# A change to a kernel

A Trainium2 kernel in raw Bass. Each change is traced through the code before it is run; then its result is given, and at the end why.

## The inputs

From the reference program:

~~~python
kernel_name = 'mk_decoder_preln_d2_seqx_r4_38a69a'
~~~

The reference program's inputs, by name, type and shape:

~~~text
x: float32 [8, 256, 256]
ctx_768: float32 [8, 256, 192]
L0_attn_Wq: float32 [4, 256, 256]
L0_attn_bq: float32 [4, 256]
L0_attn_Wk: float32 [4, 256, 256]
L0_attn_bk: float32 [4, 256]
L0_attn_Wv: float32 [4, 256, 256]
L0_attn_bv: float32 [4, 256]
L0_attn_Wo: float32 [4, 256, 256]
L0_attn_bo: float32 [4, 256]
L0_attn_W1: float32 [4, 256, 1024]
L0_attn_b1: float32 [4, 1024]
L0_attn_W2: float32 [4, 1024, 256]
L0_attn_b2: float32 [4, 256]
L0_attn_g1: float32 [4, 256]
L0_attn_be1: float32 [4, 256]
L0_attn_g2: float32 [4, 256]
L0_attn_be2: float32 [4, 256]
L0_attn_gf: float32 [256]
L0_attn_bef: float32 [256]
L0_xattn_Wv: float32 [128, 256]
L0_xattn_bv: float32 [128]
L0_xattn_Wt: float32 [128, 192]
L0_xattn_bt: float32 [128]
L0_ffn_gate_w: float32 [256, 8]
L0_ffn_w0: float32 [256, 256]
L0_ffn_b0: float32 [256]
L0_ffn_w1: float32 [256, 256]
L0_ffn_b1: float32 [256]
L1_attn_in_proj_w: float32 [1024, 256]
L1_attn_in_proj_b: float32 [1024]
L1_attn_conv_w: float32 [512, 1, 4]
L1_attn_conv_b: float32 [512]
L1_attn_x_proj_w: float32 [96, 512]
L1_attn_dt_proj_w: float32 [512, 64]
L1_attn_dt_proj_b: float32 [512]
L1_attn_out_proj_w: float32 [256, 512]
L1_attn_out_proj_b: float32 [256]
L1_attn_A_log: float32 [512, 16]
L1_attn_D: float32 [512]
L1_xattn_Wq: float32 [256, 512]
L1_xattn_Wk: float32 [192, 512]
L1_xattn_Wv: float32 [192, 512]
L1_xattn_Wo: float32 [512, 256]
L1_xattn_bo: float32 [256]
L1_ffn_Wr: float32 [256, 8]
L1_ffn_br: float32 [8]
L1_ffn_W1: float32 [8, 256, 1024]
L1_ffn_b1: float32 [8, 1024]
L1_ffn_W2: float32 [8, 1024, 256]
L1_ffn_b2: float32 [8, 256]
~~~

## The kernel

This version passes the check below. Parts that the changes do not touch are left out, as marked.

~~~python
import numpy as np
import concourse.bass as bass
from concourse import mybir
from contextlib import ExitStack
F32 = mybir.dt.float32
I32 = mybir.dt.int32
ALU = mybir.AluOpType
ACT = mybir.ActivationFunctionType
AX = mybir.AxisListType.X
P = 128
B, S, D = 8, 256, 256
N = B * S
NT = N // P
KC = D // P
PAIRS = B // 2
TT = 4
W = TT * P
L, H, HD, FF = 4, 16, 16, 1024
FM = FF // P
VA = HD + 1
LN_EPS, ATT_EPS = 1e-5, 1e-6
HX, CT, E0 = 128, 192, 8
DI, NS, DTR, KCONV = 512, 16, 64, 4
IC = DI // P
NG = 4
QH, QD = 8, 64
QI = QH * QD
QC = QI // P
NE, EF, CAP = 8, 1024, N * 2 // 8
SIM_EPS = 1e-8
DECAY_TOP = 1.0 - 2.0 ** -24
DECAY_HALF = -2.0 ** -16
DECAY_GRID = 384.0
SCALE = QD ** -0.5
ATTN_STEPS, FFN_STEPS = 9, 12
DVE_STEPS, ACT_STEPS = 116, 2
C_ID, C_TRI, C_STRICT, C_ONES, C_BD = 0, 128, 256, 384, 512
C_EVEN = C_BD + KC * H * VA
C_ODD, C_MHALF, C_SLOT = C_EVEN + 1, C_EVEN + 2, C_EVEN + 6
C_ALL = C_SLOT + 8
def shape_constants():
    c = np.zeros((P, C_ALL), np.float32)
    i = np.arange(P)
    c[:, C_ID:C_ID + P] = np.eye(P)
    c[:, C_TRI:C_TRI + P] = i[None, :] >= i[:, None]
    c[:, C_STRICT:C_STRICT + P] = i[None, :] > i[:, None]
    c[:, C_ONES:C_ONES + P] = 1.0
    for m in range(KC):
        head = (m * P + i) // HD
        same = head[:, None] == (np.arange(H * VA) // VA)[None, :]
        c[:, C_BD + m * H * VA:C_BD + (m + 1) * H * VA] = same
    c[:, C_EVEN] = (i // HD) % 2 == 0
    c[:, C_ODD] = (i // HD) % 2 == 1
    c[:, C_MHALF:C_MHALF + 4] = -0.5
    c[:, C_SLOT:C_SLOT + 8] = 512.0 * np.arange(8)
    return c
class Steps:
    def __init__(self, eng, sem):
        self.eng, self.sem, self.base, self.n = eng, sem, 0, 0
    def loop(self, it, per):
        self.enter()
        self.per = per
        self.at(it * per)
    def enter(self):
        self.start = self.base + self.n
    def at(self, done):
        self.base, self.n = self.start + done, 0
    def end_loop(self, times):
        assert self.n == self.per, (self.n, self.per)
        self.base, self.n = self.start + times * self.per, 0
    def after(self, ins):
        self.n += 1
        ins.then_inc(self.sem, 1)
        self.eng.wait_ge(self.sem, self.base + self.n)
    def apart(self, ins):
        self.n += 1
        ins.then_inc(self.sem, 1)
        hold(self.eng, self.sem, self.base + self.n)
def hold(eng, sem, value):
    eng.wait_ge(sem, value)
    eng.sem_inc(HELD[0], 1)
HELD = [None]
def attention_and_ffn(eng, body):
    body(0, (0, 0), None)
    with eng.Fori(0, L - 1) as l:
        with eng.Fori(0, PAIRS - 1) as p:
            body(l * PAIRS + p + 1, (l, p + 1), (l, p))
        body(l * PAIRS + PAIRS, (l + 1, 0), (l, PAIRS - 1))
    with eng.Fori(0, PAIRS - 1) as p:
        body((L - 1) * PAIRS + p + 1, (L - 1, p + 1), (L - 1, p))
    body(L * PAIRS, None, (L - 1, PAIRS - 1))
class Arena:
    def __init__(self, tile, at):
        self.tile, self.at, self.top = tile, at, at
    def __call__(self, *shape, rows=P):
        n = int(np.prod(shape))
        part = self.tile[0:rows, self.at:self.at + n]
        self.at += n
        if len(shape) == 2:
            part = part.rearrange("p (a b) -> p a b", a=shape[0])
        elif len(shape) == 3:
            part = part.rearrange("p (a b c) -> p a b c", a=shape[0], b=shape[1])
        return part
def decoder(nc, t, out):
    ctx = ExitStack()
    def sem(name):
        return ctx.enter_context(nc.semaphore(name))
    ts = bass.ts
    ARENA = 51 * 1024
    arena = ctx.enter_context(nc.sbuf_tensor("arena", [P, ARENA], F32))
    keep = Arena(arena, 0)
    xst = keep(NT, D)
    hst = keep(NT, D)
    const = keep(C_ALL)
    stats, mv, ve, rstd = keep(TT, 6), keep(TT, 2), keep(TT), keep(TT)
    lgall = keep(NT, 8)
    vecs = keep(7, D)
    ident, tri = const[:, C_ID:C_ID + P], const[:, C_TRI:C_TRI + P]
    strict, ones = const[:, C_STRICT:C_STRICT + P], const[:, C_ONES:C_ONES + P]
    mhalf, slot0 = const[:, C_MHALF:C_MHALF + TT], const[:, C_SLOT:C_SLOT + 8]
    def head_mask(m):
        return const[:, C_BD + m * H * VA:C_BD + (m + 1) * H * VA]
    PHASE = keep.at
    a = Arena(arena, PHASE)
    wq, wk, wv, wo = a(KC, D), a(KC, D), a(KC, D), a(KC, D)
    w1, w2 = a(KC, FF), a(FM, D)
    qkb, qkb1 = a(2 * KC), a(2 * KC)
    b1 = a(FM)
    hbuf, hT = a(TT, D), a(KC, W)
    expq = a(2 * KC, W)
    qf, kf, kE, kO = a(KC, W), a(KC, W), a(KC, W), a(KC, W)
    vaug, ktok = a(TT, H, VA), a(2, D)
    kvm = a(2, KC, H * VA)
    scm = a(8, TT, P)
    den = a(TT, H)
    att, attT = a(TT, D), a(KC, W)
    xb, r1, y, yb = a(TT, D), a(TT, D), a(TT, D), a(TT, D)
    yT, gT = a(KC, W), a(FM, W)
    zero = a(2048)
    assert a.at <= ARENA, a.at
    a = Arena(arena, PHASE)
    w_sv, w_st = a(KC, HX), a(2, HX)
    w_gate, w_pair = a(KC, E0), a(KC, 2 * D)
    w_in, w_xp, w_dt, w_out = a(KC, 2 * DI), a(IC, DTR + 2 * NS), a(DI, rows=DTR), a(IC, D)
    w_q, w_k, w_v, w_o = a(KC, QI), a(2, QI), a(2, QI), a(QC, D)
    w_r = a(KC, NE)
    cols = a(2 + 2 * IC + IC * KCONV + 3 * IC)
    sim_b, in_b = cols[:, 0:2], cols[:, 2:2 + 2 * IC]
    cw = cols[:, 10:10 + IC * KCONV].rearrange("p (c k) -> p c k", c=IC)
    conv_b, dt_b, skip = cols[:, 26:30], cols[:, 30:34], cols[:, 34:38]
    rows2 = a(4 * D + 2 * D + NE)
# ... lines 152 to 156 left out
    STAGE = a.at
# ... lines 158 to 179 left out
    picked, before, rank = a(NT, NE), a(NT, NE), a(NT, NE)
# ... lines 181 to 190 left out
    rows_to = nc.dram_tensor("rows_to_experts", (NE * CAP, D), F32, kind="Internal").ap()
    rows_back = nc.dram_tensor("rows_from_experts", (NE * CAP, D), F32, kind="Internal").ap()
    pa = [ctx.enter_context(nc.psum_tensor(f"pa{i}", [P, 512], F32)) for i in range(4)]
    pt = [ctx.enter_context(nc.psum_tensor(f"pt{i}", [P, 512], F32)) for i in range(2)]
    po = [ctx.enter_context(nc.psum_tensor(f"po{i}", [P, 512], F32)) for i in range(2)]
    const_in, x_in = sem("const_in"), [sem(f"x_in{p}") for p in range(PAIRS)]
    qkv_w_in, wo_in, w1_in, w2_in = sem("qkv_w_in"), sem("wo_in"), sem("w1_in"), sem("w2_in")
    bvo_in, ln1_in, ln2_in = sem("bvo_in"), sem("ln1_in"), sem("ln2_in")
    dve_step, pool_step, act_step = sem("dve_step"), sem("pool_step"), sem("act_step")
    var_ready, rstd_ready = sem("var_ready"), sem("rstd_ready")
    h_ready, hbuf_ready, xb_ready = sem("h_ready"), sem("hbuf_ready"), sem("xb_ready")
    tr_done, tr_out = sem("tr_done"), sem("tr_out")
    ytr_done, ytr_out = sem("ytr_done"), sem("ytr_out")
    qk_done, min_ready, exp_ready = sem("qk_done"), sem("min_ready"), sem("exp_ready")
    qf_ready, kf_ready, keo_ready = sem("qf_ready"), sem("kf_ready"), sem("keo_ready")
    v_done, vaug_ready = sem("v_done"), sem("vaug_ready")
    kv_done, kvm_ready = sem("kv_done"), sem("kvm_ready")
    sc_done, scm_ready, av_done, att_ready = sem("sc_done"), sem("scm_ready"), sem("av_done"), sem("att_ready")
    wo_done, r1_ready, y_ready, yb_ready = sem("wo_done"), sem("r1_ready"), sem("y_ready"), sem("yb_ready")
    up_done, gelu_ready, down_done, down_out = sem("up_done"), sem("gelu_ready"), sem("down_done"), sem("down_out")
    zero_ready, zeroed = sem("zero_ready"), sem("zeroed")
    out_done = sem("out_done")
    w_in_2, ctx_in, a_exp, a_ready = sem("w_in_2"), sem("ctx_in"), sem("a_exp"), sem("a_ready")
    xn_ready, xc_ready, x_kept, xf_kept = sem("xn_ready"), sem("xc_ready"), sem("x_kept"), sem("xf_kept")
    tr2_done, tr2_out = sem("tr2_done"), sem("tr2_out")
    vt_done, vt_ready, nrm_done, nrm_ready, dots_done = (sem(n) for n in ("vt_done", "vt_ready", "nrm_done", "nrm_ready", "dots_done"))
    gate_done, gl_ready, ge_ready, pair_done, eb_ready, sil_ready = (
        sem(n) for n in ("gate_done", "gl_ready", "ge_ready", "pair_done", "eb_ready", "sil_ready"))
    in_done, in_out, conv_ready, xs_ready, xp_done, xp_out = (
        sem(n) for n in ("in_done", "in_out", "conv_ready", "xs_ready", "xp_done", "xp_out"))
    dtp_done, soft_ready, dt_ready, bc_done, bc_out = (sem(n) for n in ("dtp_done", "soft_ready", "dt_ready", "bc_done", "bc_out"))
    da_ready, scan_done, hc_ready, ysum_done, yg_ready, proj_done = (
        sem(n) for n in ("da_ready", "scan_done", "hc_ready", "ysum_done", "yg_ready", "proj_done"))
# ... lines 224 to 228 left out
        sem(n) for n in ("logits_ready", "sel_ready", "rank_done", "lt_ready", "gexp_ready", "places_ready"))
# ... lines 230 to 234 left out
    LAYERS_DONE = 2 * PAIRS * (L + 1)
    W2_IN = 16 * (9 + 6 + 4)
    GROUPS = 2 * PAIRS + 4 * L * PAIRS
    TR2, XN = 14, 5
    def row(i, n):
        return vecs[:, i, :].unsqueeze(1).broadcast_to([P, n, D])
    def two(tile, s):
        return tile[:, 2 * s:2 * s + 2, :]
    block = ctx.enter_context(nc.Block())
    @block.sync
    def _(sp):
        sp.dma_start(const, t["consts"]).then_inc(const_in, 16)
        for p in range(PAIRS):
            sp.dma_start(xst[:, TT * p:TT * p + TT, :],
                         t["x"][p * W:(p + 1) * W, :].rearrange("(t p) d -> p t d", p=P)).then_inc(x_in[p], 16)
        def layer_weights(l, first):
            def after(sem, per_pair):
                if not first:
                    sp.wait_ge(sem, l * PAIRS * per_pair)
            after(v_done, 2)
# ... lines 255 to 269 left out
            sp.dma_start(w2, t["L0_attn_W2"][l].rearrange("(m p) n -> p m n", p=P)).then_inc(w2_in, 16)
            if not first:
                sp.wait_ge(h_ready, 2 * PAIRS + 2 * l * PAIRS)
            sp.dma_start(vecs[:, V_B2:, :], t["rows"][l, V_B2:].partition_broadcast(P)).then_inc(ln2_in, 16)
        layer_weights(0, True)
        sp.wait_ge(zero_ready, 1)
        for q in range(4):
            sp.dma_start(rows_to.rearrange("(q p r) d -> q p (r d)", q=4, p=P)[q], zero).then_inc(zeroed, 16)
        with sp.Fori(1, L) as l:
            layer_weights(l, False)
# ... lines 280 to 294 left out
        def context(p):
            sp.dma_start(ctxT[:, 0, :], t["ctxT"][0:P, ts(p, W)]).then_inc(ctx_in, 16)
            sp.dma_start(ctxT[0:CT - P, 1, :], t["ctxT"][P:CT, ts(p, W)]).then_inc(ctx_in, 16)
# ... lines 298 to 326 left out
    def _(pool):
        step = Steps(pool, pool_step)
        def deviations(n, c, k):
            hold(pool, var_ready, n)
            step.apart(nc.gpsimd.tensor_scalar(ve[:, c:c + k], mv[:, c:c + k, 1], LN_EPS, None, ALU.add))
            nc.gpsimd.tensor_tensor(rstd[:, c:c + k], ve[:, c:c + k], mhalf[:, 0:k], ALU.pow).then_inc(rstd_ready, 1)
        nc.gpsimd.memset(zero, 0.0).then_inc(zero_ready, 1)
        hold(pool, const_in, 16)
        with pool.Fori(0, PAIRS) as p:
# ... lines 336 to 339 left out
        step.enter()
        def layer(n, attn, ffn):
            m = n - 1
            if attn:
# ... lines 344 to 369 left out
        with pool.Fori(0, PAIRS) as p:
# ... lines 371 to 378 left out
            step.end_loop(PAIRS)
        pool.wait_ge(zeroed, 16 * 4)
        pool.wait_ge(places_ready, 1)
        pool.wait_ge(xf_kept, PAIRS + 1)
        for i in range(NT):
            for k in range(2):
                nc.gpsimd.indirect_dma_start(
                    out=rows_to, out_offset=bass.IndirectOffsetOnAxis(ap=into[k][:, i:i + 1], axis=0), in_=hst[:, i, :], in_offset=None,
                    bounds_check=NE * CAP - 1, oob_is_err=False).then_inc(scattered, 16)
        with pool.Fori(0, NE // 2) as q:
# ... lines 389 to 393 left out
        for i in range(NT):
            for k in range(2):
                nc.gpsimd.indirect_dma_start(
                    out=back[:, 2 * i + k, :], out_offset=None, in_=rows_back,
                    in_offset=bass.IndirectOffsetOnAxis(ap=outof[k][:, i:i + 1], axis=0),
                    bounds_check=NE * CAP - 1, oob_is_err=False).then_inc(back_in[i // TT], 16)
    @block.scalar
    def _(act):
        def layer(n, attn, ffn):
            m = n - 1
            def evacuate(k, dst, src):
                act.wait_ge(tr_done, 6 * n + k + 1)
                nc.scalar.copy(dst, src).then_inc(tr_out, 1)
            if attn:
                for k in range(KC):
                    evacuate(k, hT[:, k, :], pt[k][:, :])
                for j in range(2 * KC):
                    act.wait_ge(min_ready, 4 * n + j + 1)
                    nc.scalar.activation(expq[:, j, :], expq[:, j, :], ACT.Exp).then_inc(exp_ready, 1)
            if ffn:
                for s in range(2):
                    act.wait_ge(ytr_done, 2 * m + s + 1)
                    nc.scalar.copy(yT[:, :, s * S:(s + 1) * S], pt[s][:, :].rearrange("p (k t) -> p k t", k=KC)).then_inc(ytr_out, 1)
                act.wait_ge(w1_in, 32 * ffn[0] + 32)
            for half in range(2):
                if ffn:
                    for i in range(FM // 2 * half, FM // 2 * (half + 1)):
                        act.wait_ge(up_done, FM * m + i + 1)
                        nc.scalar.activation(gT[:, i, :], pa[i % 4][:, :], ACT.Gelu, bias=b1[:, i:i + 1]).then_inc(gelu_ready, 1)
                if attn and half == 0:
                    for s in range(2):
                        evacuate(2 + s, ktok[:, s, :], pt[s][:, 0:D])
            if attn:
                for s in range(2):
                    evacuate(4 + s, attT[:, :, s * S:(s + 1) * S], pt[s][:, :].rearrange("p (k t) -> p k t", k=KC))
        attention_and_ffn(act, layer)
        a_ = nc.scalar.activation
        step = Steps(act, act_step)
        act.wait_ge(w_in_2, W2_IN)
        a_(acol, acol, ACT.Exp).then_inc(a_exp, 1)
        with act.Fori(0, PAIRS) as p:
            step.loop(p, ACT_STEPS)
            def input_transposed(k):
                for s in range(2):
                    act.wait_ge(tr2_done, TR2 * p + k + s + 1)
                    nc.scalar.copy(xnT[:, :, s * S:(s + 1) * S], pt[s][:, :].rearrange("p (k t) -> p k t", k=KC)).then_inc(tr2_out, 1)
            input_transposed(0)
            for i, (full, square) in enumerate(((vT, vsq), (tT, tsq))):
# ... lines 442 to 464 left out
            act.wait_ge(xp_done, 2 * p + 2)
            nc.scalar.copy(dtr, pa[0][0:DTR, :]).then_inc(xp_out, 1)
            nc.scalar.copy(bc, pa[1][0:2 * NS, :]).then_inc(xp_out, 1)
            for c in range(IC):
                act.wait_ge(dtp_done, IC * p + c + 1)
# ... lines 470 to 473 left out
            def row_spread(g, n):
                for which, (src, dst) in enumerate(((pt, Bs), (po, Cs))):
                    act.wait_ge(bc_done, 32 * p + 8 * g + 2 * n + which + 1)
                    if n == 0 and which == 0 and g >= 2:
                        act.wait_ge(hc_ready, 16 * p + 4 * (g - 1))
                    nc.scalar.copy(dst[g % 2][:, n, :], src[n % 2][:, :]).then_inc(bc_out, 1)
            act.wait_ge(soft_u_ready, p + 1)
            step.after(a_(soft_l, soft_d, ACT.Ln))
# ... lines 482 to 495 left out
            for r in range(12):
                act.wait_ge(qkv_done, 12 * p + r + 1)
                nc.scalar.copy((qT, kT, vv)[r // 4][:, r % 4, :], pa[r % 4][:, :]).then_inc(qkv_out, 1)
            for u in range(16 + 4):
                if u < 16:
# ... lines 501 to 507 left out
                    last.then_inc(pexp_ready, 1)
                if u >= 7 and (u - 7) % 4 == 0:
                    tile = (u - 7) // 4
                    act.wait_ge(tr2_done, TR2 * p + 8 + tile + 1)
                    nc.scalar.copy(at2T[tile % 2], pt[tile % 2][:, :].rearrange("p (k t) -> p k t", k=QC)).then_inc(tr2_out, 1)
            input_transposed(12)
            step.end_loop(PAIRS)
        act.wait_ge(lt_ready, 1)
        a_(gexp, gexp, ACT.Exp).then_inc(gexp_ready, 1)
        with act.Fori(0, NE // 2) as q:
            for j in range(2):
                for s in range(2):
                    act.wait_ge(tr3_done, 4 * q + 2 * j + s + 1)
                    nc.scalar.copy(xgT[:, :, s * S:(s + 1) * S], pt[s][:, :].rearrange("p (k t) -> p k t", k=KC)).then_inc(tr3_out, 1)
                act.wait_ge(we_in[j], 64 * q + 64)
                for m in range(EF // P):
# ... lines 524 to 526 left out
    def _(dve):
        step = Steps(dve, dve_step)
        v = nc.vector
        def normalise(n, c, src, dst):
            for i, one in enumerate(src):
                last = v.bn_stats(out=stats[:, c + i, :], in_=one)
            step.apart(last)
            for i in range(len(src)):
                last = v.bn_aggr(out=mv[:, c + i, :], in_=stats[:, c + i, :])
            last.then_inc(var_ready, 1)
            dve.wait_ge(rstd_ready, n)
            for i, one in enumerate(src):
                last = v.tensor_scalar(dst[i], one, mv[:, c + i, 0:1], rstd[:, c + i:c + i + 1], ALU.subtract, ALU.mult)
            return last
        last = v.memset(vaug, 1.0)
        step.after(last)
        dve.wait_ge(const_in, 16)
        for p in range(PAIRS):
            dve.wait_ge(x_in[p], 16)
        with dve.Fori(0, PAIRS) as p:
            step.loop(p, 2)
            for s in range(2):
                at = [bass.ds(p * TT + 2 * s + i, 1) for i in range(2)]
                normalise(2 * p + s + 1, 2 * s, [xst[:, j, :].rearrange("p a d -> p (a d)") for j in at],
                          [hst[:, j, :].rearrange("p a d -> p (a d)") for j in at]).then_inc(h_ready, 1)
            step.end_loop(PAIRS)
        step.enter()
        def layer(n, attn, ffn):
            m = n - 1
            step.at(n * ATTN_STEPS + m * FFN_STEPS if ffn else 0)
            def statistics(s, rows):
                for i in (2 * s, 2 * s + 1):
                    last = v.bn_stats(out=stats[:, i, :], in_=rows[:, i, :])
                step.apart(last)
                for i in (2 * s, 2 * s + 1):
                    last = v.bn_aggr(out=mv[:, i, :], in_=stats[:, i, :])
                last.then_inc(var_ready, 1)
            def scaled(group, s, rows, dst, gamma):
                dve.wait_ge(rstd_ready, 2 * PAIRS + 4 * m + group + 1)
                for i in (2 * s, 2 * s + 1):
                    last = v.tensor_scalar(dst[:, i, :], rows[:, i, :], mv[:, i, 0:1], rstd[:, i:i + 1], ALU.subtract, ALU.mult)
                step.after(last)
                step.after(v.tensor_tensor(two(dst, s), two(dst, s), row(gamma, 2), ALU.mult))
            if ffn:
                lf, pf = ffn
                dve.wait_ge(xb_ready, m + 1)
                for s in range(2):
# ... lines 574 to 583 left out
            if attn:
                la = attn[0]
                dve.wait_ge(qkv_w_in, 64 * la + 64)
                step.after(v.tensor_scalar(qkb1, qkb, 1.0, None, ALU.add))
                for j in range(2 * KC):
                    dve.wait_ge(qk_done, 4 * n + j + 1)
                    v.tensor_scalar(expq[:, j, :], pa[j][:, :], qkb[:, j:j + 1], 0.0, ALU.add, ALU.min).then_inc(min_ready, 1)
                for j in range(2 * KC):
                    dve.wait_ge(exp_ready, 4 * n + j + 1)
                    dst = (qf if j < KC else kf)[:, j % KC, :]
                    v.scalar_tensor_tensor(dst, pa[j][:, :], qkb1[:, j:j + 1], expq[:, j, :], ALU.add, ALU.max)\
                        .then_inc(qf_ready if j < KC else kf_ready, 1)
                dve.wait_ge(kf_ready, KC * n + KC)
                v.tensor_scalar(kE, kf, const[:, C_EVEN:C_EVEN + 1], None, ALU.mult).then_inc(keo_ready, 1)
                v.tensor_scalar(kO, kf, const[:, C_ODD:C_ODD + 1], None, ALU.mult).then_inc(keo_ready, 1)
                dve.wait_ge(bvo_in, 16 * la + 16)
                for s in range(2):
                    dve.wait_ge(v_done, 2 * n + s + 1)
                    for i in range(2):
                        last = v.tensor_tensor(vaug[:, 2 * s + i, :, 0:HD],
                                               po[s][:, ts(i, D)].rearrange("p (h e) -> p h e", h=H),
                                               vecs[:, V_BV, :].rearrange("p (h e) -> p h e", h=H), ALU.add)
                    last.then_inc(vaug_ready, 1)
                for i in range(2 * KC):
                    dve.wait_ge(kv_done, 4 * n + i + 1)
                    v.tensor_tensor(kvm[:, i // KC, i % KC, :], pa[i][:, 0:H * VA], head_mask(i % KC), ALU.mult)\
                        .then_inc(kvm_ready, 1)
            def mask_scores(tile):
                if tile >= 2:
                    dve.wait_ge(av_done, 4 * n + tile - 1)
                for g in range(4):
                    i = 4 * tile + g
                    dve.wait_ge(sc_done, 16 * n + i + 1)
                    v.tensor_tensor(scm[:, i % 8, :, :], pa[g][:, :].rearrange("p (h q) -> p h q", h=4),
                                    tri.unsqueeze(1).broadcast_to([P, 4, P]), ALU.mult).then_inc(scm_ready, 1)
            def divide(tile):
                dve.wait_ge(av_done, 4 * n + tile + 1)
                num = po[tile % 2][:, 0:H * VA].rearrange("p (h e) -> p h e", h=H)
                step.after(v.tensor_scalar(den[:, tile, :], num[:, :, HD], ATT_EPS, None, ALU.add))
                step.after(v.reciprocal(den[:, tile, :], den[:, tile, :]))
                v.tensor_tensor(att[:, tile, :].rearrange("p (h e) -> p h e", h=H), num[:, :, 0:HD],
                                den[:, tile, :].unsqueeze(2).broadcast_to([P, H, HD]), ALU.mult).then_inc(att_ready, 1)
            def ffn_residual(s):
                dve.wait_ge(down_done, 2 * m + s + 1)
                dve.wait_ge(yb_ready, 2 * m + s + 1)
                v.tensor_tensor(two(r1, s), po[s][:, :].rearrange("p (t d) -> p t d", t=2), two(yb, s), ALU.add).then_inc(down_out, 1)
                dve.wait_ge(down_out, 2 * m + s + 1)
                statistics(s, r1)
            def ffn_normalised(s):
                scaled(2 + s, s, r1, r1, V_G2)
                v.tensor_tensor(hst[:, bass.ds(pf * TT + 2 * s, 2), :], two(r1, s), row(V_BE2, 2), ALU.add).then_inc(h_ready, 1)
            if attn:
                mask_scores(0)
            if ffn:
                ffn_residual(0)
            if attn:
                mask_scores(1)
            if ffn:
                ffn_residual(1)
            if attn:
                divide(0)
                mask_scores(2)
                divide(1)
            if ffn:
                ffn_normalised(0)
            if attn:
                mask_scores(3)
                divide(2)
            if ffn:
                ffn_normalised(1)
            if attn:
                divide(3)
            assert step.n == (ATTN_STEPS if attn else 0) + (FFN_STEPS if ffn else 0)
        attention_and_ffn(dve, layer)
        step.at(L * PAIRS * (ATTN_STEPS + FFN_STEPS))
        dve.wait_ge(w_in_2, W2_IN)
        dve.wait_ge(a_exp, 1)
        dve.wait_ge(h_ready, LAYERS_DONE)
        v.tensor_scalar(acol, acol, -1.0, None, ALU.mult).then_inc(a_ready, 1)
        dve.wait_ge(a_ready, 1)
        with dve.Fori(0, PAIRS) as p:
            step.loop(p, DVE_STEPS)
            xct, xnt = [xc[:, i, :] for i in range(TT)], [xn[:, i, :] for i in range(TT)]
            def wide(r, n):
                return r.unsqueeze(1).broadcast_to([P, n, r.shape[1]])
            def normalised(k):
                normalise(GROUPS + 6 * p + k + 1, 0, xct, xnt).then_inc(xn_ready, 1)
# ... lines 671 to 693 left out
            for i in range(TT):
                dve.wait_ge(pair_done, TT * p + i + 1)
                v.tensor_tensor(eb[:, i, :], (po[0], pa[1], pa[2], pa[3])[i][:, :], r_pair, ALU.add).then_inc(eb_ready, 1)
            dve.wait_ge(ge_ready, p + 1)
            step.after(v.tensor_reduce(gsum, lg, AX, ALU.add))
# ... lines 699 to 727 left out
            dve.wait_ge(soft_e_ready, p + 1)
            v.tensor_scalar(soft_d, soft_e, 1.0, None, ALU.add).then_inc(soft_u_ready, 1)
            dve.wait_ge(soft_u_ready, p + 1)
            step.after(v.scalar_tensor_tensor(soft_e, soft_d, 1.0, soft_e, ALU.subtract, ALU.subtract))
# ... lines 732 to 762 left out
            for u in range(16 + 5):
                if u < 16:
                    dve.wait_ge(s2_done, 16 * p + u + 1)
                    step.after(v.tensor_reduce(mx[:, u % 4, :], pa[u % 2][:, :].rearrange("p (b j) -> p b j", b=2), AX, ALU.max))
                    v.tensor_scalar(nm[:, u % 4, :], mx[:, u % 4, :], -SCALE, None, ALU.mult).then_inc(nm_ready, 1)
                if 1 <= u < 17:
                    w = u - 1
# ... lines 770 to 779 left out
                if u >= 8 and (u - 8) % 4 == 0:
                    tile = (u - 8) // 4
                    dve.wait_ge(wo2_done, 4 * p + tile + 1)
                    v.tensor_tensor(xct[tile], po[tile % 2][:, 0:D], xct[tile], ALU.add).then_inc(wo2_out, 1)
            dve.wait_ge(wo2_out, 4 * p + 4)
            v.tensor_tensor(xc, xc, wide(r_xo, TT), ALU.add).then_inc(xc_ready, 1)
# ... lines 786 to 791 left out
        def each(row):
            return row.unsqueeze(2).broadcast_to([P, NT, NE])
        dve.wait_ge(logits_ready, PAIRS)
        for e in range(NE):
# ... lines 796 to 798 left out
            step.after(v.tensor_reduce(cnt[:, :, e], cmp3, AX, ALU.add))
        v.tensor_scalar(sel, cnt, 2.0, None, ALU.is_lt).then_inc(sel_ready, 1)
        for k in range(2):
            last = v.tensor_scalar(top[k], cnt, float(k), None, ALU.is_equal)
# ... lines 803 to 813 left out
        dve.wait_ge(gexp_ready, 1)
        step.after(v.tensor_scalar(gate[0], gexp, 1.0, None, ALU.add))
        step.after(v.reciprocal(gate[0], gate[0]))
        step.after(v.tensor_tensor(gate[1], gate[0], gexp, ALU.mult))
# ... lines 818 to 828 left out
        def experts_out(q, first):
            for j in range(2):
                dve.wait_ge(we_in[j], 64 * q + 64)
                if not first:
                    dve.wait_ge(ye_kept[j], 16 * q)
                for s in range(2):
                    dve.wait_ge(down3_done[j], 2 * q + s + 1)
                    v.tensor_tensor(two(ye[j], s), po[s][:, :].rearrange("p (t d) -> p t d", t=2),
                                    b2e[j].unsqueeze(1).broadcast_to([P, 2, D]), ALU.add).then_inc(ye_ready[j], 1)
        experts_out(0, True)
        with dve.Fori(1, NE // 2) as q:
            experts_out(q, False)
# ... lines 841 to 847 left out
    def _(pe):
        mm = nc.tensor.matmul
        def transposed(dst, src):
            return nc.tensor.transpose(dst, src, ident)
        pe.wait_ge(const_in, 16)
        def layer(n, attn, ffn):
            m = n - 1
            def scores(tile):
                for e in range(4):
                    for g in range(4):
                        if e == 0 and tile:
                            pe.wait_ge(scm_ready, 16 * n + 4 * tile + g - 3)
                        c = e // 2
                        keys = (kO if e % 2 else kE)[ts(g, 32), c, ts(tile, P)]
                        last = mm(pa[g][:, ts(e, P)], keys, qf[ts(g, 32), c, ts(tile, P)], start=True, stop=True)
                        if e == 3:
                            last.then_inc(sc_done, 1)
            def weigh(tile):
                if tile >= 2:
                    pe.wait_ge(att_ready, 4 * n + tile - 1)
                elif ffn:
                    pe.wait_ge(down_out, 2 * m + tile + 1)
                s, num = tile // 2, po[tile % 2]
                if tile % 2:
                    for c in range(KC):
                        mm(num[:, 0:H * VA], qf[:, c, ts(tile, P)], kvm[:, s, c, :], start=c == 0, stop=c == KC - 1)
                for g in range(4):
                    pe.wait_ge(scm_ready, 16 * n + 4 * tile + g + 1)
                    for e in range(4):
                        h = 8 * (e // 2) + 2 * g + e % 2
                        last = mm(num[:, ts(h, VA)], scm[:, (4 * tile + g) % 8, e, :], vaug[:, tile, h, :],
                                  start=tile % 2 == 0, stop=True, skip_group_check=True)
                last.then_inc(av_done, 1)
            def attention_transposed(s):
                pe.wait_ge(att_ready, 4 * n + 2 * s + 2)
                for k in range(KC):
                    for i in range(2):
                        last = transposed(pt[s][:, ts(2 * k + i, P)], att[:, 2 * s + i, ts(k, P)])
                last.then_inc(tr_done, 1)
            def project(s):
                pe.wait_ge(tr_out, 6 * n + 4 + s + 1)
                pe.wait_ge(scm_ready, 16 * n + 13 + s)
                for i in range(2):
                    for k in range(KC):
                        last = mm(pa[s][:, ts(i, D)], attT[:, k, ts(2 * s + i, P)], wo[:, k, :], start=k == 0, stop=k == KC - 1)
                last.then_inc(wo_done, 1)
            def up(half):
                for i in range(FM // 2 * half, FM // 2 * (half + 1)):
                    if half:
                        pe.wait_ge(gelu_ready, FM * m + i - 3)
                    elif attn:
                        pe.wait_ge((qf_ready, kf_ready)[i // KC], KC * n + i % KC + 1)
                    for k in range(KC):
                        last = mm(pa[i % 4][:, :], w1[:, k, ts(i, P)], yT[:, k, :], start=k == 0, stop=k == KC - 1)
                    last.then_inc(up_done, 1)
            def down(s):
                if attn:
                    pe.wait_ge(vaug_ready, 2 * n + s + 1)
                for i in range(2):
                    for c in range(FM):
                        if s == 0 and i == 0:
                            pe.wait_ge(gelu_ready, FM * m + c + 1)
                        last = mm(po[s][:, ts(i, D)], gT[:, c, ts(2 * s + i, P)], w2[:, c, :], start=c == 0, stop=c == FM - 1)
                last.then_inc(down_done, 1)
            if attn:
                la = attn[0]
                pe.wait_ge(hbuf_ready, n + 1)
                if ffn:
                    pe.wait_ge(tr_out, 6 * n)
                for k in range(KC):
                    for i in range(TT):
                        last = transposed(pt[k][:, ts(i, P)], hbuf[:, i, ts(k, P)])
                    last.then_inc(tr_done, 1)
                pe.wait_ge(qkv_w_in, 64 * la + 64)
                pe.wait_ge(tr_out, 6 * n + 2)
                if ffn:
                    pe.wait_ge(scm_ready, 16 * n)
                    pe.wait_ge(r1_ready, 2 * m + 2)
                for j in range(2 * KC):
                    for k in range(KC):
                        last = mm(pa[j][:, :], (wq if j < KC else wk)[:, k, ts(j % KC, P)], hT[:, k, :], start=k == 0, stop=k == KC - 1)
                    last.then_inc(qk_done, 1)
                if ffn:
                    pe.wait_ge(att_ready, 4 * n)
                for s in range(2):
                    for i in range(2):
                        for k in range(KC):
                            last = mm(po[s][:, ts(i, D)], hT[:, k, ts(2 * s + i, P)], wv[:, k, :], start=k == 0, stop=k == KC - 1)
                    last.then_inc(v_done, 1)
            if ffn:
                lf = ffn[0]
                pe.wait_ge(tr_out, 6 * n + (2 if attn else 0))
                for s in range(2):
                    pe.wait_ge(y_ready, 2 * m + s + 1)
                    for k in range(KC):
                        for i in range(2):
                            last = transposed(pt[s][:, ts(2 * k + i, P)], y[:, 2 * s + i, ts(k, P)])
                    last.then_inc(ytr_done, 1)
                pe.wait_ge(w1_in, 32 * lf + 32)
                pe.wait_ge(ytr_out, 2 * m + 2)
                up(0)
            if attn:
                pe.wait_ge(kf_ready, KC * n + KC)
                for s in range(2):
                    for c in range(KC):
                        last = transposed(pt[s][:, ts(c, P)], kf[:, c, ts(2 * s, P)])
                    last.then_inc(tr_done, 1)
            if ffn:
                up(1)
            if attn:
                pe.wait_ge(vaug_ready, 2 * n + 2)
                pe.wait_ge(tr_out, 6 * n + 4)
                for i in range(2 * KC):
                    if ffn:
                        pe.wait_ge(gelu_ready, FM * m + i + 5)
                    mm(pa[i][:, 0:H * VA], ktok[:, i // KC, ts(i % KC, P)], vaug[:, 2 * (i // KC), :, :].rearrange("p h e -> p (h e)"),
                       start=True, stop=True).then_inc(kv_done, 1)
                pe.wait_ge(keo_ready, 2 * n + 2)
                pe.wait_ge(kvm_ready, 4 * n + 4)
                scores(0)
            if ffn:
                pe.wait_ge(w2_in, 16 * lf + 16)
                down(0)
            if attn:
                scores(1)
            if ffn:
                down(1)
            if attn:
                pe.wait_ge(wo_in, 16 * la + 16)
                weigh(0)
                scores(2)
                weigh(1)
                scores(3)
                attention_transposed(0)
                weigh(2)
                project(0)
                weigh(3)
                attention_transposed(1)
                project(1)
        attention_and_ffn(pe, layer)
        pe.wait_ge(w_in_2, W2_IN)
        with pe.Fori(0, PAIRS) as p:
            def input_transposed(k, n):
                pe.wait_ge(xn_ready, XN * p + n)
                for s in range(2):
                    if k:
                        pe.wait_ge(tr2_out, TR2 * p + k + s - 1)
                    for c in range(KC):
                        for i in range(2):
                            last = transposed(pt[s][:, ts(2 * c + i, P)], xn[:, 2 * s + i, ts(c, P)])
                    last.then_inc(tr2_done, 1)
                pe.wait_ge(tr2_out, TR2 * p + k + 2)
# ... lines 1000 to 1003 left out
            pe.wait_ge(ctx_in, 32 * p + 32)
            mm(pa[1][:, :], w_st[:, 0, :], ctxT[:, 0, :], start=True, stop=False)
            mm(pa[1][:, :], w_st[0:CT - P, 1, :], ctxT[0:CT - P, 1, :], start=False, stop=True).then_inc(vt_done, 1)
            pe.wait_ge(vt_ready, 4 * p + 4)
            for i in range(TT):
                mm(pa[2][:, i:i + 1], vsq[:, ts(i, P)], ones[:, 0:1], start=True, stop=True)
            mm(pa[3][:, :], ones, tsq, start=True, stop=True).then_inc(nrm_done, 1)
            for s in range(2):
                for i in range(2):
                    last = mm(po[s][:, ts(i, S)], vT[:, ts(2 * s + i, P)], tT[:, s * S:(s + 1) * S], start=True, stop=True)
                last.then_inc(dots_done, 1)
            input_transposed(2, 2)
# ... lines 1016 to 1019 left out
            for i in range(TT):
                for c in range(KC):
                    last = mm((po[0], pa[1], pa[2], pa[3])[i][:, :], xnT[:, c, ts(i, P)], w_pair[:, c, :], start=c == 0, stop=c == KC - 1)
                last.then_inc(pair_done, 1)
            input_transposed(4, 3)
# ... lines 1025 to 1039 left out
            for c in range(IC):
                mm(pa[c][:, :], w_dt[:, ts(c, P)], dtr, start=True, stop=True).then_inc(dtp_done, 1)
            def row_spread(g, n):
                k = 8 * g + 2 * n
                for which, bank in enumerate((pt, po)):
                    if k >= 4:
                        pe.wait_ge(bc_out, 32 * p + k + which - 3)
                    r = which * NS + g * NG + n
                    mm(bank[n % 2][:, :], ident[0:2 * NS, r:r + 1].broadcast_to([2 * NS, P]), bc,
                       start=True, stop=True).then_inc(bc_done, 1)
            for n in range(NG):
                row_spread(0, n)
# ... lines 1052 to 1082 left out
            def scores2(u):
                tile, j, e = u // 4, u % 4 // 2, u % 2
                if u >= 2:
                    pe.wait_ge(pexp_ready, 16 * p + u - 1)
                for b in range(2):
                    last = mm(pa[e][:, b * S:(b + 1) * S], qT[ts(e, QD), 2 * j + b, ts(tile, P)],
                              kT[ts(e, QD), 2 * j + b, (tile // 2) * S:(tile // 2 + 1) * S], start=True, stop=True)
                last.then_inc(s2_done, 1)
            def weights_transposed(u):
                pe.wait_ge(pexp_ready, 16 * p + u + 1)
                if u >= 2:
                    pe.wait_ge(pT_out, 16 * p + u - 1)
                for b in range(2):
                    for k in range(2):
                        last = transposed(pa[2 + u % 2][:, ts(2 * b + k, P)], pexp[u % 2][:, b, ts(k, P)])
                last.then_inc(pT_done, 1)
            def weigh2(u):
                tile, h0 = u // 4, 4 * (u % 4 // 2) + u % 2
                pe.wait_ge(pT_out, 16 * p + u + 1)
                if u % 4 == 0 and tile >= 2:
                    pe.wait_ge(wo2_out, 4 * p + tile - 1)
                for b in range(2):
                    for k in range(2):
                        last = mm(po[tile % 2][:, ts(h0 + 2 * b, QD)], pT[u % 2][:, 2 * b + k, :],
                                  vv[:, 2 * (tile // 2) + k, ts(h0 + 2 * b, QD)], start=k == 0, stop=k == 1)
                last.then_inc(av2_done, 1)
            def project2(tile):
                pe.wait_ge(at2_ready, 4 * p + tile + 1)
                pe.wait_ge(tr2_out, TR2 * p + 8 + tile - 1)
                for c in range(QC):
                    last = transposed(pt[tile % 2][:, ts(c, P)], at2[tile % 2][:, ts(c, P)])
                last.then_inc(tr2_done, 1)
                pe.wait_ge(tr2_out, TR2 * p + 8 + tile + 1)
                for c in range(QC):
                    last = mm(po[tile % 2][:, 0:D], at2T[tile % 2][:, c, :], w_o[:, c, :], start=c == 0, stop=c == QC - 1)
                last.then_inc(wo2_done, 1)
# ... lines 1119 to 1134 left out
        mm(pa[0][:, 0:NT * NE], strict, flat_sel, start=True, stop=True)
        mm(pa[1][:, 0:NT * NE], ones, flat_sel, start=True, stop=True).then_inc(rank_done, 1)
        def experts(q, first):
            for j in range(2):
# ... lines 1139 to 1202 left out
def kernel(**inputs):
    import concourse.bacc as bacc
    from concourse.bass_utils import run_bass_kernel_spmd as run
    arrays = host_arrays(inputs)
    nc = bacc.Bacc("TRN2", target_bir_lowering=False, num_devices=1)
    aps = {k: nc.dram_tensor("in_" + k, a.shape, F32, kind="ExternalInput").ap() for k, a in arrays.items()}
    out = nc.dram_tensor("out", (N, D), F32, kind="ExternalOutput").ap()
    decoder(nc, aps, out)
    r = run(nc, [{"in_" + k: a for k, a in arrays.items()}], core_ids=[0])
    return r.results[0]["out"].reshape(B, S, D)
~~~

## The check

Each version is built for the chip and then run in the instruction-level simulator with its race detector on. The run must end, and the outputs must be finite and agree with the reference within bounds. A version can fail by a data race, a semaphore race, a deadlock, NaN or inf, wrong values, a read of memory that it has not written, or a refusal by the build. The simulator fills memory that was never written with NaN and refuses most reads of bytes that still belong to an earlier tile. The race detector takes semaphore waits and drains, with what follows from them, as order. Queue order serves between TensorE's matmuls and transposes, except in the row-tile case below; on another engine it does not order a compute instruction's write after an earlier compute instruction's read, whatever the distance. It also counts as data races, when nothing orders them, two engines on one PSUM bank and 32-partition quadrant, reads included; two matmuls from different row tiles of one tiling mode into one bank and quadrant; and two Pool instructions in which different Q7 cores both read or both write the same 16 partitions, the cores being counted from each operand's start partition. A wait on an engine's compute instruction covers its earlier compute instructions. Most reads of SBUF or PSUM bytes last written under another tensor's name are refused, padding included.

## Change 1, to the kernel above

~~~diff
--- before.py
+++ after.py
@@ -17,7 +17,8 @@
 W = TT * P
 L, H, HD, FF = 4, 16, 16, 1024
 FM = FF // P
-VA = HD + 1
+VA = 32
+HB = P // VA
 LN_EPS, ATT_EPS = 1e-5, 1e-6
 HX, CT, E0 = 128, 192, 8
 DI, NS, DTR, KCONV = 512, 16, 64, 4
@@ -35,7 +36,7 @@
 ATTN_STEPS, FFN_STEPS = 9, 12
 DVE_STEPS, ACT_STEPS = 116, 2
 C_ID, C_TRI, C_STRICT, C_ONES, C_BD = 0, 128, 256, 384, 512
-C_EVEN = C_BD + KC * H * VA
+C_EVEN = C_BD + KC * P
 C_ODD, C_MHALF, C_SLOT = C_EVEN + 1, C_EVEN + 2, C_EVEN + 6
 C_ALL = C_SLOT + 8
 def shape_constants():
@@ -45,10 +46,7 @@
     c[:, C_TRI:C_TRI + P] = i[None, :] >= i[:, None]
     c[:, C_STRICT:C_STRICT + P] = i[None, :] > i[:, None]
     c[:, C_ONES:C_ONES + P] = 1.0
-    for m in range(KC):
-        head = (m * P + i) // HD
-        same = head[:, None] == (np.arange(H * VA) // VA)[None, :]
-        c[:, C_BD + m * H * VA:C_BD + (m + 1) * H * VA] = same
+    c[:, C_BD:C_BD + KC * P] = (i // HD)[:, None] == (np.arange(KC * P) // VA)[None, :]
     c[:, C_EVEN] = (i // HD) % 2 == 0
     c[:, C_ODD] = (i // HD) % 2 == 1
     c[:, C_MHALF:C_MHALF + 4] = -0.5
@@ -118,8 +116,7 @@
     ident, tri = const[:, C_ID:C_ID + P], const[:, C_TRI:C_TRI + P]
     strict, ones = const[:, C_STRICT:C_STRICT + P], const[:, C_ONES:C_ONES + P]
     mhalf, slot0 = const[:, C_MHALF:C_MHALF + TT], const[:, C_SLOT:C_SLOT + 8]
-    def head_mask(m):
-        return const[:, C_BD + m * H * VA:C_BD + (m + 1) * H * VA]
+    head_mask = const[:, C_BD:C_BD + KC * P]
     PHASE = keep.at
     a = Arena(arena, PHASE)
     wq, wk, wv, wo = a(KC, D), a(KC, D), a(KC, D), a(KC, D)
@@ -130,13 +127,14 @@
     expq = a(2 * KC, W)
     qf, kf, kE, kO = a(KC, W), a(KC, W), a(KC, W), a(KC, W)
     vaug, ktok = a(TT, H, VA), a(2, D)
-    kvm = a(2, KC, H * VA)
+    kvm = a(2, KC, KC * P)
+    num = [a(H // HB, P) for _ in range(2)]
     scm = a(8, TT, P)
     den = a(TT, H)
     att, attT = a(TT, D), a(KC, W)
     xb, r1, y, yb = a(TT, D), a(TT, D), a(TT, D), a(TT, D)
     yT, gT = a(KC, W), a(FM, W)
-    zero = a(2048)
+    zero = gT[:, 0:4, :].rearrange("p m t -> p (m t)")
     assert a.at <= ARENA, a.at
     a = Arena(arena, PHASE)
     w_sv, w_st = a(KC, HX), a(2, HX)
@@ -206,6 +204,7 @@
     v_done, vaug_ready = sem("v_done"), sem("vaug_ready")
     kv_done, kvm_ready = sem("kv_done"), sem("kvm_ready")
     sc_done, scm_ready, av_done, att_ready = sem("sc_done"), sem("scm_ready"), sem("av_done"), sem("att_ready")
+    num_out, numT_done = sem("num_out"), sem("numT_done")
     wo_done, r1_ready, y_ready, yb_ready = sem("wo_done"), sem("r1_ready"), sem("y_ready"), sem("yb_ready")
     up_done, gelu_ready, down_done, down_out = sem("up_done"), sem("gelu_ready"), sem("down_done"), sem("down_out")
     zero_ready, zeroed = sem("zero_ready"), sem("zeroed")
@@ -423,9 +422,22 @@
                 if attn and half == 0:
                     for s in range(2):
                         evacuate(2 + s, ktok[:, s, :], pt[s][:, 0:D])
-            if attn:
-                for s in range(2):
-                    evacuate(4 + s, attT[:, :, s * S:(s + 1) * S], pt[s][:, :].rearrange("p (k t) -> p k t", k=KC))
+            def weighed(tile):
+                act.wait_ge(av_done, 4 * n + tile + 1)
+                nc.scalar.copy(num[tile % 2], po[tile % 2][:, :].rearrange("p (b q) -> p b q", b=H // HB)).then_inc(num_out, 1)
+            def attention_evacuated(s):
+                evacuate(4 + s, attT[:, :, s * S:(s + 1) * S], pt[s][:, :].rearrange("p (k t) -> p k t", k=KC))
+            if not ffn:
+                act.wait_ge(zeroed, 16 * 4)
+            if attn:
+                weighed(0)
+                weighed(1)
+                act.wait_ge(numT_done, 4 * n + 1)
+                weighed(2)
+                attention_evacuated(0)
+                act.wait_ge(numT_done, 4 * n + 2)
+                weighed(3)
+                attention_evacuated(1)
         attention_and_ffn(act, layer)
         a_ = nc.scalar.activation
         step = Steps(act, act_step)
@@ -538,8 +550,8 @@
             for i, one in enumerate(src):
                 last = v.tensor_scalar(dst[i], one, mv[:, c + i, 0:1], rstd[:, c + i:c + i + 1], ALU.subtract, ALU.mult)
             return last
-        last = v.memset(vaug, 1.0)
-        step.after(last)
+        step.after(v.memset(vaug, 0.0))
+        step.after(v.memset(vaug[:, :, :, HD], 1.0))
         dve.wait_ge(const_in, 16)
         for p in range(PAIRS):
             dve.wait_ge(x_in[p], 16)
@@ -606,7 +618,7 @@
                     last.then_inc(vaug_ready, 1)
                 for i in range(2 * KC):
                     dve.wait_ge(kv_done, 4 * n + i + 1)
-                    v.tensor_tensor(kvm[:, i // KC, i % KC, :], pa[i][:, 0:H * VA], head_mask(i % KC), ALU.mult)\
+                    v.tensor_tensor(kvm[:, i // KC, i % KC, :], pa[i][:, 0:KC * P], head_mask, ALU.mult)\
                         .then_inc(kvm_ready, 1)
             def mask_scores(tile):
                 if tile >= 2:
@@ -617,8 +629,8 @@
                     v.tensor_tensor(scm[:, i % 8, :, :], pa[g][:, :].rearrange("p (h q) -> p h q", h=4),
                                     tri.unsqueeze(1).broadcast_to([P, 4, P]), ALU.mult).then_inc(scm_ready, 1)
             def divide(tile):
-                dve.wait_ge(av_done, 4 * n + tile + 1)
-                num = po[tile % 2][:, 0:H * VA].rearrange("p (h e) -> p h e", h=H)
+                dve.wait_ge(numT_done, 4 * n + tile + 1)
+                num = pt[tile % 2][:, :].rearrange("p (h e) -> p h e", h=H)
                 step.after(v.tensor_scalar(den[:, tile, :], num[:, :, HD], ATT_EPS, None, ALU.add))
                 step.after(v.reciprocal(den[:, tile, :], den[:, tile, :]))
                 v.tensor_tensor(att[:, tile, :].rearrange("p (h e) -> p h e", h=H), num[:, :, 0:HD],
@@ -864,20 +876,29 @@
                             last.then_inc(sc_done, 1)
             def weigh(tile):
                 if tile >= 2:
-                    pe.wait_ge(att_ready, 4 * n + tile - 1)
+                    pe.wait_ge(num_out, 4 * n + tile - 1)
                 elif ffn:
                     pe.wait_ge(down_out, 2 * m + tile + 1)
-                s, num = tile // 2, po[tile % 2]
-                if tile % 2:
-                    for c in range(KC):
-                        mm(num[:, 0:H * VA], qf[:, c, ts(tile, P)], kvm[:, s, c, :], start=c == 0, stop=c == KC - 1)
-                for g in range(4):
-                    pe.wait_ge(scm_ready, 16 * n + 4 * tile + g + 1)
-                    for e in range(4):
-                        h = 8 * (e // 2) + 2 * g + e % 2
-                        last = mm(num[:, ts(h, VA)], scm[:, (4 * tile + g) % 8, e, :], vaug[:, tile, h, :],
-                                  start=tile % 2 == 0, stop=True, skip_group_check=True)
+                s, bank = tile // 2, po[tile % 2]
+                for b in range(H // HB):
+                    c, half = b // 2, b % 2
+                    if tile % 2:
+                        mm(bank[:, ts(b, P)], kvm[:, s, c, ts(half, P)], qf[:, c, ts(tile, P)], start=True, stop=True)
+                    for j in range(HB):
+                        h = HB * b + j
+                        g, e = 2 * half + j // 2, 2 * c + j % 2
+                        if c == 0 and j % 2 == 0:
+                            pe.wait_ge(scm_ready, 16 * n + 4 * tile + g + 1)
+                        last = mm(bank[ts(j, VA), ts(b, P)], vaug[:, tile, h, :], scm[:, (4 * tile + g) % 8, e, :],
+                                  start=tile % 2 == 0, stop=True, skip_group_check=True, tile_position=(0, VA * j))
                 last.then_inc(av_done, 1)
+            def weighed_transposed(tile):
+                pe.wait_ge(num_out, 4 * n + tile + 1)
+                if tile == 2:
+                    pe.wait_ge(tr_out, 6 * n + 5)
+                for b in range(H // HB):
+                    last = transposed(pt[tile % 2][:, ts(b, P)], num[tile % 2][:, b, :])
+                last.then_inc(numT_done, 1)
             def attention_transposed(s):
                 pe.wait_ge(att_ready, 4 * n + 2 * s + 2)
                 for k in range(KC):
@@ -928,7 +949,7 @@
                         last = mm(pa[j][:, :], (wq if j < KC else wk)[:, k, ts(j % KC, P)], hT[:, k, :], start=k == 0, stop=k == KC - 1)
                     last.then_inc(qk_done, 1)
                 if ffn:
-                    pe.wait_ge(att_ready, 4 * n)
+                    pe.wait_ge(num_out, 4 * n)
                 for s in range(2):
                     for i in range(2):
                         for k in range(KC):
@@ -960,8 +981,8 @@
                 for i in range(2 * KC):
                     if ffn:
                         pe.wait_ge(gelu_ready, FM * m + i + 5)
-                    mm(pa[i][:, 0:H * VA], ktok[:, i // KC, ts(i % KC, P)], vaug[:, 2 * (i // KC), :, :].rearrange("p h e -> p (h e)"),
-                       start=True, stop=True).then_inc(kv_done, 1)
+                    mm(pa[i][:, 0:KC * P], ktok[:, i // KC, ts(i % KC, P)],
+                       vaug[:, 2 * (i // KC), ts(i % KC, H // KC), :].rearrange("p h e -> p (h e)"), start=True, stop=True).then_inc(kv_done, 1)
                 pe.wait_ge(keo_ready, 2 * n + 2)
                 pe.wait_ge(kvm_ready, 4 * n + 4)
                 scores(0)
@@ -976,12 +997,16 @@
                 pe.wait_ge(wo_in, 16 * la + 16)
                 weigh(0)
                 scores(2)
+                weighed_transposed(0)
                 weigh(1)
                 scores(3)
+                weighed_transposed(1)
+                weigh(2)
                 attention_transposed(0)
-                weigh(2)
+                weigh(3)
+                weighed_transposed(2)
                 project(0)
-                weigh(3)
+                weighed_transposed(3)
                 attention_transposed(1)
                 project(1)
         attention_and_ffn(pe, layer)
~~~

### Trace

1. The diff in order.
- `VA` goes from 17 to 32, and `HB = 4` is new.
- `C_EVEN = C_BD + KC * P`: the mask shrinks from 544 to 256 columns, so `C_ALL` and PHASE drop by 32. `head_mask` becomes one [P, 256] slice.
- `kvm` becomes (2, 2, 256), `num` is two [P, 4, 128] tiles, and `zero` becomes a view of `gT[:, 0:4, :]`.
- Semaphores `num_out` and `numT_done` are added.
- ACT copies `po` into `num`, waits for `zeroed` in the first body, and interleaves the `attT` evacuations.
- DVE does two memsets of `vaug`, uses a 256-wide mask product, and `divide` reads `pt`.
- PE gets a transposed `weigh` with column tiles, `weighed_transposed`, a changed wait before the v matmuls, 256-wide kv, and a new tail order.

2. Space, in fp32 per partition: `vaug` 1088 to 2048 (+960), `kvm` 1088 to 1024 (−64), `num` +1024, `zero` −2048, constants −32. The net is −160, and the second phase shifts down by 32. No overflow follows.

3. Is the mask right? Partition i of chunk c holds local head `i // 16`, 0..7, and column k holds local head `k // 32`, 0..7. The same matrix serves both chunks. The kv matmul takes `vaug[:, 2 * (i // KC), ts(i % KC, 8), :]`, heads 8c..8c+7, 256 columns, matching `pa[i][:, 0:KC * P]`. Cross-chunk products are zero by head, so dropping them loses nothing.

4. Are `vaug` columns 17 to 31 written before PE reads them? `step.after(v.memset(vaug, 0.0))` covers all 32, then column 16 is set to 1.0 after a wait, so the two writes are ordered. PE reads after `vaug_ready`, incremented later on DVE behind both waits. `dve_step` now starts at 2; `enter` takes `base + n`, so later bases shift themselves. `ATTN_STEPS` is still 1 + 4·2 = 9.

5. Does `zero` over `gT` collide? Pool memsets it, SP waits `zero_ready` and issues four DMAs of 16 each. ACT in body 0 runs `act.wait_ge(zeroed, 16 * 4)` since `ffn` is None; the first Gelu write to `gT` is in body 1. The wait asks for the total of all four, which by the Trainium skill's DMA page means all data has landed. SP needs nothing from ACT to get there in the printed lines. Shape: 4·512 = 2048, the [128, 8·256] that `rows_to` wants.

6. Head mapping in `weigh`: scores put head 8(e//2)+2g+e%2 at `pa[g]`, slot e. With h = 4b+j, c = b//2, g = 2·half + j//2, e = 2c + j%2, the formula gives 8c+4·half+j = h. Checks: b=0, j=3 gives g=1, e=1, head 3; b=3, j=2 gives g=3, e=2, head 14. The `scm_ready` waits occur at b=0 (g=0,1) and b=1 (g=2,3); b=2,3 reuse these. All four are met before use.

7. Shapes: `vaug[:, tile, h, :]` is [128, 32] stationary, `scm` [128, 128] moving, output partitions 32j, columns b·128. `tile_position=(0, VA * j)` agrees with the output's start partition, as the TensorE page of the Trainium skill requires. K is 128, so every one of these is in row tile 0, and queue order holds among them and with the full-array matmul.

8. Do the accumulate bits survive? Even tile: each (j, b) block has one `start=True` matmul; a later b clears only bits in quadrant j, not data (PSUM page of the Trainium skill), and nothing adds afterwards. Odd tile: for b, the 128-partition matmul starts, then four `start=False` matmuls add onto block b at once; the next b's start clears bits only after block b is complete. Had the full matmuls for all b come first, the sums would be lost, but the loop nests them. All 512 columns × 128 partitions are written before ACT copies.

9. Transposition back: `num[:, b, :]` is [(j,e), q]; its transpose lands at `pt[q, 128b + 32j + e]` = 32h + e. `divide` rearranges with h=16, so e has 32 entries and `num[:, :, HD]` is the sum. The DVE product has one PSUM input.

10. `po` hazards. weigh(2) waits `num_out` 4n+1, weigh(3) 4n+2, the copies of tiles 0 and 1. weigh(0) and weigh(1) wait `down_out`; in body 0 PE has already waited `vaug_ready` 2. The next body's v matmuls wait `num_out` 4n. The last body, without attention, writes `po` in `down`; PE earlier waited `num_out` for tile 3 in `weighed_transposed(3)`. Each reader is done.

11. `pt` hazards. wT0 and wT1 follow `tr_out` 6n+4, so the `ktok` evacuations are over. attT0 into `pt[0]` waits `att_ready` 4n+2, covering divide 0 and 1. wT2 into `pt[0]` waits `tr_out` 6n+5. wT3 into `pt[1]` relies on divide(1), already covered by that 4n+2. attT1 waits 4n+4, covering divide 2 and 3. The next body waits `tr_out` 6n, hence evacuation 5. No bank is read and written unordered.

12. `num` reuse: ACT waits `numT_done` 4n+1 before tile 2 and 4n+2 before tile 3. In the next body, does tile 0 overwrite `num[0]` before wT2 has read it? `av_done` 4(n+1)+1 comes from a later PE instruction, which covers the earlier transposes. `den` and `att` are rewritten after `numT_done` of the next body, behind PE's wait for `att_ready` 4n+4.

13. Deadlock, n=1 in order. PE weigh0 (scm 20, down_out 1); scores2 needs mask(1), which DVE does before divide(0). wT0 needs `num_out` 5, ACT's first copy. DVE divide(0) then mask(2), which scores3 needs; wT0 precedes scores3, so no cycle. ACT copies tile 1, wT1 runs, weigh2 follows, divide(1) gives `att_ready` 6, attT0 runs. ACT copies tile 2 (`av_done` 7), evacuates 4 (`tr_done` 11), meets `numT_done` 6. weigh3 needs mask(3), which DVE reaches after divide(1) and `ffn_normalised(0)`. wT2 has `num_out` 7 and `tr_out` 11. ACT copies tile 3, wT3 runs, divide(3) gives 8, attT1 and evacuation 5 close. Body 0 runs the same without ffn, and the loop bodies only shift the numbers.

14. `scm` slots: mask(2) waits `av_done` 4n+1, mask(3) 4n+2, still incremented after the last read of the tile. `project(0)` still waits `scm_ready` 16n+13, and `project(1)` 16n+14, for their `pa` banks.

15. Left-out lines: `layer_weights`, the second-phase loads and `host_arrays` are partly unseen; nothing printed conflicts with the new sizes.

16. Forecast: no fault found. The riskiest access is the column-tiled accumulation on odd tiles, closed by the full matmul with `start=True` sitting inside the b loop; the next is wT2 into `pt[0]`, closed by `pe.wait_ge(tr_out, 6 * n + 5)`. The version should pass.

Verdict before the run: it passes the check (chance of passing: 88 in 100).

### Result

The version passed the check.

## Why change 1 passed

A near version failed with a data race:

~~~text
RaceCondition: Single-core race (core 0)
WRITE(arena) without proper synchronization with prior op READ(arena) that updates zeroed to 64, but this WRITE only waited on zeroed >= 0. The prior op is SDMA packets on HWDGE queue of SP (qSPDynamicHW) engines 0,1,2,3,4,5,6,7,8,9,10,11,12,13,14,15 (#19 on engine 0).
Prior Instruction I-72 :  SP DMACopy out=[dt.float32@rows_to_experts_set+786432:[[2048, 128], [1, 2048]]] in=[dt.float32@arena_set+41222:[[52224, 128], [1, 2048]]] queue=qSPDynamicHW mode=Copy oob_is_err=True cce_op=AluOpType.bypass single_packet=False ant_dge_precooked=True  update:S[zeroed]+=16
[cut]
~~~

From that version to this one:

~~~diff
--- before.py
+++ after.py
@@ -428,4 +428,6 @@
             def attention_evacuated(s):
                 evacuate(4 + s, attT[:, :, s * S:(s + 1) * S], pt[s][:, :].rearrange("p (k t) -> p k t", k=KC))
+            if not ffn:
+                act.wait_ge(zeroed, 16 * 4)
             if attn:
                 weighed(0)
~~~

The change makes `zero` a view of `gT[:, 0:4, :]`, so the bytes that four SP DMAs read to clear `rows_to` are the bytes that ACT's Gelu writes as `gT[:, i, :]`. In the passing kernel before the change `zero = a(2048)` had its own space, and no such order was needed.

The line that keeps the view right is `act.wait_ge(zeroed, 16 * 4)` under `if not ffn:`. The first body has `ffn` None and writes no `gT`, so ACT meets the wait before its first Gelu in the second body. Four DMAs of 16 reach 64 only when all have finished; the DMA page of the Trainium skill says that only the full count shows that the data has landed.

The near version lacks just these two lines. Its message names the read side: SP's DMACopy with the `rows_to_experts` output, updating `zeroed` to 64, against a WRITE of `arena` that "only waited on zeroed >= 0". The cut message does not print the writer; it is likely the first Gelu into `gT`.

The other tight place is the odd-tile sum in `weigh`: each `start=True` matmul stands inside the `b` loop, so a later clear of bits meets only finished blocks.

On a chip. No chip run of this version is shown, and a pass in the simulator leaves that open.

The trace in hindsight. The forecast was right. Step 5 decided it: it found the shared bytes and closed them with the wait on 64, the very lines that the near version lacks. The final step nevertheless ranked the column-tiled sum and the `pt[0]` reuse as riskiest, and left `zero` out. Steps 1 and 2 miscount the constants: the mask goes from 544 to 256 columns, so `C_ALL` and PHASE drop by 288, not 32. The net of step 2 is therefore 960 − 64 + 1024 − 2048 − 288 = −416, not −160, and the second phase shifts down by 288; its finding of no overflow stands. The result settles, for the simulator, the bit order of step 8 and the wait cycle of step 13. Step 15 rested on left-out lines, which the pass bears out.

To carry over. When a buffer that a DMA reads becomes a view of a compute buffer, check that the first engine to write those bytes waits for the full count of every DMA still reading them.
